# Attentional factorization machine with pairwise attention scores, linear term and sigmoid

A Trainium2 kernel in raw Bass, and a series of changes to it. Each change is traced through the code, then its result is given.

The batch of 2048 runs as 32 fills of 64 samples, and each fill has 16 rounds of pairwise field products. The gpsimd queue gathers embedding rows into two alternating `rows` buffers, and the tensor engine transposes them into PSUM, where the scalar engine copies them to `V`. The vector engine forms the products in `X`, the tensor engine applies the attention weights into `Z`, the scalar engine applies ReLU into `H`, and the tensor engine sums scores into `SG`. The vector engine multiplies scores by the masked, `p`-weighted Gram matrices and reduces them into `part`; final matmuls add the linear term and a sigmoid gives the output. Hand-written semaphores order every hand-over between queues, and the two `SG` banks and two `rows` buffers alternate by fill parity.

## The inputs

The reference program's inputs, by name, type and shape:

~~~text
r_x: int32 [32, 2048]
L0_rec_emb_v: float32 [12500, 64]
L0_rec_at_w: float32 [64, 64]
L0_rec_at_b: float32 [64]
L0_rec_at_h: float32 [64, 1]
L0_rec_p: float32 [64, 1]
L0_rec_w0: float32 []
L0_rec_w1: float32 [12500, 1]
~~~

## The kernel

This version passes the check below.

~~~python
import itertools
from contextlib import ExitStack
import concourse.bass as bass
from concourse import mybir
FIELDS, BATCH, EMB, HID, VOCAB = 32, 2048, 64, 64, 12500
QUARTERS = 4
NB = BATCH // QUARTERS
NM = NB // QUARTERS
FILL_M = 4
FILLS = NM // FILL_M
GROUP = FILL_M * QUARTERS
TILES = 2 * FILL_M
GATHERS = 2 * TILES
STEPS = FIELDS // 4
ROUNDS = 2 * STEPS
COLS = GROUP * FIELDS
ORDER = [(s, g) for s in range(STEPS) for g in range(2)]
FIRST_ORDER = [(s, g) for g in range(2) for s in range(STEPS // 2)] + ORDER[ROUNDS // 2:]
TURN_BEFORE = 8
SCORED_AFTER = {3: (-1, (6, 7)), 7: (0, (0, 1)), 11: (0, (2, 3)), 15: (0, (4, 5))}
LAST_STEPS = (6, 7)
X_SLOTS, H_SLOTS, Z_SLOTS = 4, 4, 3
ROW = EMB + 1
EMB_AT, W1_AT = (1, 0), (0, EMB)
JOINT = EMB + 2
RUN = 8
CHUNKS = VOCAB // (128 * RUN)
MAIN = 128 * RUN * CHUNKS
TAIL_RUN = 4
TAIL = (VOCAB - MAIN) // TAIL_RUN
PLAIN_FILLS = 3
HALF_CHUNKS = ((0, CHUNKS // 2), (CHUNKS // 2, CHUNKS))
def segments(s):
    n = FIELDS - 1 - 2 * s
    return [(s, FIELDS - n, n, 0), (STEPS * 2 - 1 - s, n, FIELDS - n, GROUP * n)]
def z_slot(r):
    return (r if r < TURN_BEFORE else r + 1) % Z_SLOTS
TURN_SLOT = TURN_BEFORE % Z_SLOTS
def z_before(r):
    if r == 2:
        return -3
    if r < 2:
        return r - 2
    return r - 2 if TURN_BEFORE <= r < TURN_BEFORE + 2 else r - 3
def afm_kernel(nc, r_x, emb_v, at_w, at_b, at_h, p, w0, w1, out):
    fp32, bf16 = mybir.dt.float32, mybir.dt.bfloat16
    int32, uint32 = mybir.dt.int32, mybir.dt.uint32
    ALU = mybir.AluOpType
    ACT = mybir.ActivationFunctionType
    AX = mybir.AxisListType
    table = nc.dram_tensor("table", (VOCAB, JOINT), fp32, kind="Internal").ap()
    ctx = ExitStack()
    with ctx:
        def sb(name, shape, dt=fp32):
            return ctx.enter_context(nc.sbuf_tensor(name, shape, dt))
        def ps(name, shape):
            return ctx.enter_context(nc.psum_tensor(name, shape, fp32))
        def sem(name):
            return ctx.enter_context(nc.semaphore(name))
        w_sb = sb("w_sb", [128, HID])
        bias = sb("bias", [128, 1])
        hcol = sb("hcol", [128, 1])
        pcol = sb("pcol", [128, 1])
        pmask = sb("pmask", [128, 2])
        w0_sb = sb("w0_sb", [QUARTERS, 1])
        ident = sb("ident", [128, 128])
        score_w = sb("score_w", [128, FIELDS // 2, FIELDS])
        zeros = sb("zeros", [128, COLS], bf16)
        upper = sb("upper", [128, FIELDS])
        jrow_i = sb("jrow_i", [128, FIELDS], int32)
        prow_i = sb("prow_i", [128, 1], int32)
        bits_i = sb("bits_i", [128, 4], int32)
        row_i = sb("row_i", [128, 1])
        row_q = sb("row_q", [128, 1])
        pick_Q = sb("pick_Q", [128, QUARTERS])
        pick = sb("pick", [128, 2 * QUARTERS - 1])
        idx_raw = sb("idx_raw", [128, NB], int32)
        idx = sb("idx", [128, NB], uint32)
        joint_idx = sb("joint_idx", [128, NB], uint32)
        raw_w1 = sb("raw_w1", [128, CHUNKS, RUN])
        joined = sb("joined", [128, CHUNKS, RUN, JOINT])
        tail = sb("tail", [TAIL, TAIL_RUN, JOINT])
        tail_w1 = sb("tail_w1", [TAIL, TAIL_RUN])
        rows = [sb(f"rows{i}", [128, TILES, 2, ROW]) for i in range(2)]
        V = [sb(f"V{i}", [128, 2 * GROUP, FIELDS]) for i in range(2)]
        pV = sb("pV", [128, 2 * GROUP, 2, 2, FIELDS // 2])
        X = sb("X", [128, X_SLOTS, 2, 2 * COLS])
        H = sb("H", [128, H_SLOTS, 2, 2 * COLS])
        gram = [sb(f"gram{i}", [128, GROUP, FIELDS]) for i in range(2)]
        prod = sb("prod", [128, GROUP, FIELDS])
        idx_wrap, idx_sum = [z[:, :, :].rearrange("p b j -> p (b j)") for z in (gram[0], prod)]
        part = sb("part", [128, FILLS * GROUP])
        w1_all = sb("w1_all", [128, QUARTERS, NM])
        y_sb = sb("y_sb", [QUARTERS, QUARTERS, NM])
        warm = sb("warm", [QUARTERS, 1])
        Z = ps("Z", [128, Z_SLOTS, 2, COLS])
        SG = [ps(f"SG{i}", [128, GROUP, FIELDS]) for i in range(2)]
        logit = Z[0:QUARTERS, 0:2, :, 0:NM].rearrange("a s h m -> a (s h) m")
        idx_loaded = sem("idx_loaded")
        idx_chain = sem("idx_chain")
        idx_ready = sem("idx_ready")
        w1_loaded = sem("w1_loaded")
        joined_loaded = [sem(f"joined_loaded{k}") for k in range(2)]
        tail_loaded = sem("tail_loaded")
        w1_joined = sem("w1_joined")
        w1_cleared = sem("w1_cleared")
        table_stored = sem("table_stored")
        small_loaded = sem("small_loaded")
        iotas_ready = sem("iotas_ready")
        mask_chain = sem("mask_chain")
        consts_ready = sem("consts_ready")
        pmask_ready = sem("pmask_ready")
        score_w_cleared = sem("score_w_cleared")
        ident_cleared = sem("ident_cleared")
        ident_ready = sem("ident_ready")
        w1_first = sem("w1_first")
        first_rows = [sem(f"first_rows{g}") for g in range(2)]
        first_turned = sem("first_turned")
        first_v = sem("first_v")
        second_rows = sem("second_rows")
        rows_gathered = [sem(f"rows_gathered{i}") for i in range(2)]
        rows_turned = sem("rows_turned")
        w1_kept = sem("w1_kept")
        v_ready = sem("v_ready")
        pv_ready = sem("pv_ready")
        x_ready = sem("x_ready")
        z_ready = sem("z_ready")
        hid_ready = sem("hid_ready")
        scored = sem("scored")
        gram_ready = sem("gram_ready")
        gram_masked = sem("gram_masked")
        prod_ready = sem("prod_ready")
        part_ready = sem("part_ready")
        sigmoid_loaded = sem("sigmoid_loaded")
        logit_ready = sem("logit_ready")
        y_ready = sem("y_ready")
        y_stored = sem("y_stored")
        block = ctx.enter_context(nc.Block())
        def over_fills(eng, fill):
            fill(0, 0, True, False)
            with eng.Fori(1, FILLS - 2, 2) as t:
                fill(t, 1, False, False)
                fill(t + 1, 0, False, False)
            fill(FILLS - 1, (FILLS - 1) % 2, False, True)
        def gathered(t, parity):
            return 16 * GATHERS // 2 * (t - parity)
        @block.sync
        def _(sp):
            for q in range(QUARTERS):
                sp.dma_start(idx_raw[q * FIELDS:(q + 1) * FIELDS, :],
                             r_x[:, q * NB:(q + 1) * NB]).then_inc(idx_loaded, 16)
            def chunks(dram, c0, c1):
                return dram[0:MAIN, :].rearrange("(c p r) k -> p c r k", p=128, r=RUN)[:, c0:c1, :, :]
            last_rows = [dram[MAIN:VOCAB, :].rearrange("(p r) k -> p r k", r=TAIL_RUN) for dram in (emb_v, table)]
            sp.dma_start(raw_w1[:, :, :], w1[0:MAIN, :].rearrange("(c p r) o -> p c (r o)", p=128, r=RUN)).then_inc(w1_loaded, 16)
            sp.dma_start(tail_w1[:, :], w1[MAIN:VOCAB, :].rearrange("(p r) o -> p (r o)", r=TAIL_RUN)).then_inc(w1_loaded, 16)
            for g in range(2):
                sp.wait_ge(first_rows[g], 16 * GATHERS // 2)
            sp.dma_start(tail[:, :, 1:1 + EMB], last_rows[0]).then_inc(tail_loaded, 16)
            for k, (c0, c1) in enumerate(HALF_CHUNKS):
                for c in range(c0, c1):
                    sp.dma_start(joined[:, c, :, 1:1 + EMB], chunks(emb_v, c, c + 1)[:, 0, :, :]).then_inc(joined_loaded[k], 16)
            sp.wait_ge(w1_joined, 4)
            sp.wait_ge(tail_loaded, 16)
            sp.dma_start(last_rows[1], tail[:, :, :]).then_inc(table_stored, 16)
            for k, (c0, c1) in enumerate(HALF_CHUNKS):
                sp.wait_ge(joined_loaded[k], 16 * (c1 - c0))
                sp.dma_start(chunks(table, c0, c1), joined[:, c0:c1, :, :]).then_inc(table_stored, 16)
            sp.wait_ge(y_ready, 1)
            sp.dma_start(out.rearrange("(q a m) o -> a q (m o)", q=QUARTERS, a=QUARTERS), y_sb[:, :, :]).then_inc(y_stored, 16)
            sp.wait_ge(y_stored, 16)
        @block.gpsimd
        def _(pool):
            nc.gpsimd.iota(prow_i[:, :], pattern=[[0, 1]], base=0, channel_multiplier=1)
            nc.gpsimd.iota(jrow_i[:, :], pattern=[[1, FIELDS]], base=0, channel_multiplier=0).then_inc(iotas_ready, 1)
            nc.gpsimd.memset(ident[:, :], 0.0).then_inc(ident_cleared, 1)
            pool.wait_ge(ident_cleared, 1)
            nc.gpsimd.affine_select(out=ident[:, :], in_=ident[:, :], compare_op=ALU.not_equal, fill=1.0, base=0,
                                    pattern=[[-1, 128]], channel_multiplier=1).then_inc(ident_ready, 1)
            flat = table.rearrange("v (k o) -> (v k) o", o=1)
            def gather(t):
                joint = t >= PLAIN_FILLS
                source, at_rows = (flat, joint_idx) if joint else (emb_v, idx)
                for g in range(2):
                    for m in range(FILL_M):
                        for half in range(2):
                            col = (2 * half + g) * NM + t * FILL_M + m
                            c0, c1 = (0, ROW) if joint else (EMB_AT[half], EMB_AT[half] + EMB)
                            arrived = first_rows[g] if t == 0 else second_rows if t == 1 else rows_gathered[t % 2]
                            pool.indirect_dma_start(out=rows[t % 2][:, g * FILL_M + m, half, c0:c1], out_offset=None,
                                                    in_=source,
                                                    in_offset=bass.IndirectOffsetOnAxis(ap=at_rows[:, col:col + 1], axis=0)
                                                    ).then_inc(arrived, 16)
            plain_w1 = iter([(Q, n) for n in range(PLAIN_FILLS * FILL_M) for Q in range(QUARTERS)])
            def gather_w1(k):
                for Q, n in itertools.islice(plain_w1, k):
                    at = bass.IndirectOffsetOnAxis(ap=idx[:, Q * NM + n:Q * NM + n + 1], axis=0)
                    pool.indirect_dma_start(out=w1_all[:, Q, n:n + 1], out_offset=None, in_=w1,
                                            in_offset=at).then_inc(w1_first, 16)
            for half in range(2):
                nc.gpsimd.memset(rows[0][:, :, half, W1_AT[half]], 0.0).then_inc(w1_cleared, 1)
            pool.wait_ge(idx_ready, 1)
            gather(0)
            pool.wait_ge(w1_loaded, 32)
            for c in (0, 1 + EMB):
                nc.gpsimd.tensor_copy(joined[:, :, :, c], raw_w1[:, :, :]).then_inc(w1_joined, 1)
                nc.gpsimd.tensor_copy(tail[:, :, c], tail_w1[:, :]).then_inc(w1_joined, 1)
            pool.wait_ge(idx_ready, 2)
            gather(1)
            pool.wait_ge(first_turned, 2)
            gather(2)
            pool.wait_ge(rows_turned, 1)
            pool.wait_ge(idx_ready, 4)
            pool.wait_ge(table_stored, 16 * 3)
            gather(3)
            for t in range(4, FILLS):
                pool.wait_ge(rows_turned, t - 2)
                pool.wait_ge(w1_kept, 2 * (t - 3))
                gather(t)
                gather_w1(1)
            gather_w1(PLAIN_FILLS * GATHERS)
        @block.vector
        def _(dve):
            dve.wait_ge(idx_loaded, 16 * QUARTERS)
            for k, (m0, m1) in enumerate(((0, FILL_M), (FILL_M, NM))):
                raws, wrap, total, ok = [z[:, :].rearrange("p (a m) -> p a m", a=QUARTERS)[:, :, m0:m1]
                                         for z in (idx_raw, idx_wrap, idx_sum, idx)]
                nc.vector.tensor_scalar(wrap, raws, 0.0, float(VOCAB), ALU.is_lt, ALU.mult).then_inc(idx_chain, 1)
                dve.wait_ge(idx_chain, 2 * k + 1)
                nc.vector.tensor_tensor(total, raws, wrap, ALU.add).then_inc(idx_chain, 1)
                dve.wait_ge(idx_chain, 2 * k + 2)
                nc.vector.tensor_scalar(ok, total, 0.0, float(VOCAB - 1), ALU.max, ALU.min).then_inc(idx_ready, 1)
            dve.wait_ge(idx_ready, 2)
            for half in range(2):
                cols = slice(half * 2 * NM, (half + 1) * 2 * NM)
                nc.vector.tensor_scalar(joint_idx[:, cols], idx[:, cols], float(JOINT), float(half), ALU.mult, ALU.add
                                        ).then_inc(idx_ready, 1)
            nc.vector.memset(zeros[:, :], 0.0)
            nc.vector.memset(score_w[:, :, :], 0.0).then_inc(score_w_cleared, 1)
            nc.vector.memset(pick[:, :], 0.0).then_inc(mask_chain, 1)
            dve.wait_ge(iotas_ready, 1)
            dve.wait_ge(mask_chain, 1)
            nc.vector.memset(pick[:, QUARTERS - 1:QUARTERS], 1.0)
            nc.vector.tensor_scalar(bits_i[:, 0:1], prow_i[:, :], 15, 1, ALU.bitwise_and, ALU.logical_shift_left)
            nc.vector.tensor_scalar(bits_i[:, 1:2], prow_i[:, :], 4, 1, ALU.logical_shift_right, ALU.bitwise_and)
            nc.vector.tensor_scalar(bits_i[:, 2:3], prow_i[:, :], 4, 2, ALU.logical_shift_right, ALU.bitwise_and)
            nc.vector.tensor_scalar(bits_i[:, 3:4], prow_i[:, :], 6, None, ALU.logical_shift_right).then_inc(mask_chain, 1)
            dve.wait_ge(mask_chain, 2)
            nc.vector.tensor_tensor(row_i[:, :], bits_i[:, 0:1], bits_i[:, 1:2], ALU.add)
            nc.vector.tensor_tensor(row_q[:, :], bits_i[:, 2:3], bits_i[:, 3:4], ALU.add).then_inc(mask_chain, 1)
            dve.wait_ge(mask_chain, 3)
            nc.vector.tensor_scalar(upper[:, :], jrow_i[:, :], row_i[:, :], None, ALU.is_gt)
            nc.vector.tensor_scalar(pick_Q[:, :], jrow_i[:, 0:QUARTERS], row_q[:, :], None, ALU.is_equal).then_inc(mask_chain, 1)
            nc.vector.memset(pmask[:, :], 0.0).then_inc(mask_chain, 1)
            dve.wait_ge(small_loaded, 16 * 9)
            dve.wait_ge(score_w_cleared, 1)
            for half in range(2):
                rng = slice(64 * half, 64 * half + 64)
                for slot in range(FIELDS // 2):
                    c = half * (FIELDS // 2) + slot
                    last = nc.vector.tensor_copy(score_w[rng, slot, c:c + 1], hcol[rng, :])
            last.then_inc(consts_ready, 1)
            dve.wait_ge(mask_chain, 5)
            for half in range(2):
                rng = slice(64 * half, 64 * half + 64)
                last = nc.vector.tensor_copy(pmask[rng, half:half + 1], pcol[rng, :])
            last.then_inc(pmask_ready, 1)
            def mask_gram(t, parity):
                dve.wait_ge(gram_ready, t + 1)
                shape = [128, GROUP, FIELDS - 1]
                nc.vector.tensor_tensor(gram[parity][:, :, 1:FIELDS], SG[parity][:, :, 1:FIELDS],
                                        upper[:, 1:FIELDS].unsqueeze(1).to_broadcast(shape), ALU.mult
                                        ).then_inc(gram_masked, 1)
            def weigh(t, parity):
                dve.wait_ge(gram_masked, t + 1)
                dve.wait_ge(scored, STEPS * (t + 1))
                nc.vector.tensor_tensor(prod[:, :, 1:FIELDS], SG[parity][:, :, 1:FIELDS], gram[parity][:, :, 1:FIELDS],
                                        ALU.mult).then_inc(prod_ready, 1)
            def sum_pairs(t):
                dve.wait_ge(prod_ready, t + 1)
                nc.vector.tensor_reduce(part[:, bass.ds(t * GROUP, GROUP)], prod[:, :, 1:FIELDS], AX.X, ALU.add
                                        ).then_inc(part_ready, 1)
            def products(t, parity, first, last):
                if not first:
                    dve.wait_ge(v_ready, t)
                for r, (s, g) in enumerate(FIRST_ORDER if first else ORDER):
                    if first and r in (0, STEPS // 2):
                        dve.wait_ge(first_v, g + 1)
                    if r == 8:
                        mask_gram(t, parity)
                    if r == 10 and not first:
                        weigh(t - 1, 1 - parity)
                    if r == 12 and not first:
                        sum_pairs(t - 1)
                    if not first:
                        dve.wait_ge(z_ready, ROUNDS * t + r - 2 * X_SLOTS + 1)
                    elif s >= X_SLOTS:
                        dve.wait_ge(z_ready, FIRST_ORDER.index((s - X_SLOTS, g)) + 1)
                    for slot, j0, nj, c0 in segments(s):
                        shape = [128, 2, GROUP, nj]
                        b0, x0 = g * GROUP, g * COLS + c0
                        vj = V[parity][:, b0:b0 + GROUP, j0:FIELDS].unsqueeze(1).to_broadcast(shape)
                        vi = V[parity][:, b0:b0 + GROUP, 2 * slot:2 * slot + 2].rearrange("p b c -> p c b")
                        xo = X[:, s % X_SLOTS, :, x0:x0 + GROUP * nj].rearrange("p c (b j) -> p c b j", j=nj)
                        last_one = nc.vector.tensor_tensor(xo, vj, vi.unsqueeze(3).to_broadcast(shape), ALU.mult)
                    last_one.then_inc(x_ready, 1)
            over_fills(dve, products)
            weigh(FILLS - 1, (FILLS - 1) % 2)
            sum_pairs(FILLS - 1)
        @block.scalar
        def _(act):
            def keep_v(t, parity):
                act.wait_ge(rows_turned, t)
                if not (isinstance(t, int) and t == 1):
                    act.wait_ge(x_ready, ROUNDS * (t - 1))
                    act.wait_ge(gram_ready, t - 1)
                nc.scalar.copy(V[parity][:, :, :], Z[:, TURN_SLOT, :, :].rearrange("p g (b f) -> p (g b) f", f=FIELDS)
                               ).then_inc(v_ready, 1)
            def keep_pv(t, parity, half):
                if isinstance(t, int) and t == 0:
                    act.wait_ge(first_v, 2)
                    act.wait_ge(pmask_ready, 1)
                else:
                    act.wait_ge(v_ready, t)
                    act.wait_ge(gram_ready, t)
                nc.scalar.activation(pV[:, :, half, :, :], V[parity][:, :, :].rearrange("p b (i c) -> p b c i", c=2),
                                     ACT.Copy, scale=pmask[:, half:half + 1]).then_inc(pv_ready, 1)
            def keep_w1(t, parity):
                for half in range(2):
                    src = rows[parity][:, :, half, W1_AT[half]].rearrange("p (g m) -> p g m", g=2)
                    nc.scalar.copy(w1_all[:, 2 * half:2 * half + 2, bass.ds(t * FILL_M, FILL_M)], src
                                   ).then_inc(w1_kept, 1)
            for half in range(2):
                lo, hi = half * 64, half * 64 + 64
                nc.scalar.dma_start(pcol[lo:hi, :], p).then_inc(small_loaded, 16)
                nc.scalar.dma_start(bias[lo:hi, :], at_b.rearrange("(h o) -> h o", o=1)).then_inc(small_loaded, 16)
                nc.scalar.dma_start(hcol[lo:hi, :], at_h).then_inc(small_loaded, 16)
            nc.scalar.dma_start(w0_sb[:, :], w0.to_broadcast([QUARTERS, 1])).then_inc(small_loaded, 16)
            for half in range(2):
                nc.scalar.dma_start(w_sb[64 * half:64 * half + 64, :], at_w).then_inc(small_loaded, 16)
            act.wait_ge(small_loaded, 16 * 9)
            act.wait_ge(w1_cleared, 2)
            nc.scalar.activation(warm[:, :], w0_sb[:, :], ACT.Sigmoid).then_inc(sigmoid_loaded, 1)
            def first_keep_v(g):
                act.wait_ge(first_turned, g + 1)
                nc.scalar.copy(V[0][:, g * GROUP:(g + 1) * GROUP, :], SG[1][:, :, :]).then_inc(first_v, 1)
            first_keep_v(0)
            def relus(t, parity, first, last):
                for r in range(ROUNDS):
                    if not last and not first:
                        if r == 8:
                            keep_v(t + 1, 1 - parity)
                        if r == 10:
                            keep_pv(t + 1, 1 - parity, 0)
                        if r == 12:
                            keep_w1(t + 1, 1 - parity)
                        if r == 14:
                            keep_pv(t + 1, 1 - parity, 1)
                    if first and r == STEPS // 2:
                        first_keep_v(1)
                        for half in range(2):
                            keep_pv(0, 0, half)
                    act.wait_ge(z_ready, ROUNDS * t + r + 1)
                    s, g = (FIRST_ORDER if first else ORDER)[r]
                    if g == 0 and (not first or s >= H_SLOTS):
                        act.wait_ge(scored, STEPS * t + s - H_SLOTS + 1)
                    nc.scalar.activation(H[:, s % H_SLOTS, :, COLS * g:COLS * g + COLS], Z[:, z_slot(r), :, :], ACT.Relu,
                                         bias=bias[:, 0:1]).then_inc(hid_ready, 1)
                if first:
                    keep_v(1, 1)
                    for half in range(2):
                        keep_pv(1, 1, half)
            over_fills(act, relus)
            act.wait_ge(logit_ready, 1)
            nc.scalar.activation(y_sb[:, :, :], logit,
                                 ACT.Sigmoid, bias=w0_sb[:, 0:1]).then_inc(y_ready, 1)
        @block.tensor
        def _(pe):
            def turn(t, parity):
                if isinstance(t, int) and t == 1:
                    pe.wait_ge(second_rows, 16 * GATHERS)
                else:
                    pe.wait_ge(rows_gathered[parity], gathered(t, parity))
                embs = rows[parity][:, :, :, :].rearrange("p t h k -> p t (h k)")
                for g in range(2):
                    for m in range(FILL_M):
                        last = nc.tensor.transpose(Z[:, TURN_SLOT, g, 128 * m:128 * m + 128],
                                                   embs[:, g * FILL_M + m, 1:1 + 2 * EMB], ident[:, :])
                last.then_inc(rows_turned, 1)
            def first_turn(g):
                pe.wait_ge(first_rows[g], 16 * GATHERS // 2)
                if g == 1:
                    pe.wait_ge(first_v, 1)
                embs = rows[0][:, :, :, :].rearrange("p t h k -> p t (h k)")
                banked = SG[1][:, :, :].rearrange("p b f -> p (b f)")
                for m in range(FILL_M):
                    last = nc.tensor.transpose(banked[:, 128 * m:128 * m + 128],
                                               embs[:, g * FILL_M + m, 1:1 + 2 * EMB], ident[:, :])
                last.then_inc(first_turned, 1)
            def keep_busy(n):
                for _ in range(n):
                    nc.tensor.matmul(SG[0][0:32, :, :], zeros[:, 0:32], zeros[:, :].rearrange("p (b j) -> p b j", j=FIELDS),
                                     start=True, stop=True)
            def hidden(t, r, first, last):
                pe.wait_ge(x_ready, ROUNDS * t + r + 1)
                if r == TURN_BEFORE + 2 and not first and not last:
                    pe.wait_ge(v_ready, t + 1)
                elif not first or r >= Z_SLOTS:
                    pe.wait_ge(hid_ready, ROUNDS * t + z_before(r) + 1)
                pe.nop(nofuse=True)
                s, g = (FIRST_ORDER if first else ORDER)[r]
                for half in range(2):
                    k = slice(64 * half, 64 * half + 64)
                    for par in range(2):
                        done = nc.tensor.matmul(Z[64 * par:64 * par + 64, z_slot(r), half, :], w_sb[k, :],
                                                X[k, s % X_SLOTS, par, COLS * g:COLS * g + COLS], start=True, stop=True)
                done.then_inc(z_ready, 1)
            def scores(t, parity, s):
                order = FIRST_ORDER if isinstance(t, int) and t == 0 else ORDER
                pe.wait_ge(hid_ready, ROUNDS * t + order.index((s, 1)) + 1)
                if s == 0:
                    pe.wait_ge(gram_masked, t + 1)
                for slot, j0, nj, c0 in segments(s):
                    for g in range(2):
                        for half in range(2):
                            at = 32 * (2 * g + half)
                            hid = H[:, s % H_SLOTS, half, g * COLS + c0:g * COLS + c0 + GROUP * nj]
                            last = nc.tensor.matmul(SG[parity][at:at + 32, :, j0:FIELDS], score_w[:, slot, :],
                                                    hid.rearrange("p (b j) -> p b j", j=nj),
                                                    start=(s == 0 and c0 == 0), stop=(s == STEPS - 1 and c0 > 0),
                                                    skip_group_check=True)
                last.then_inc(scored, 1)
            def grams(t, parity):
                pe.wait_ge(pv_ready, 2 * t + 2)
                if not (isinstance(t, int) and t <= 1):
                    pe.wait_ge(prod_ready, t - 1)
                for b in range(GROUP):
                    for g in range(2):
                        for half in range(2):
                            at = 32 * (2 * g + half)
                            last = nc.tensor.matmul(SG[parity][at:at + 32, b, :],
                                                    pV[:, g * GROUP + b, half, :, :].rearrange("p c i -> p (c i)"),
                                                    V[parity][:, g * GROUP + b, :], start=(b == 0), stop=(b == GROUP - 1),
                                                    skip_group_check=True)
                last.then_inc(gram_ready, 1)
            pe.wait_ge(ident_ready, 1)
            pe.wait_ge(consts_ready, 1)
            pe.wait_ge(small_loaded, 16 * 9)
            first_turn(0)
            keep_busy(8)
            def products(t, parity, first, last):
                for r in range(ROUNDS):
                    if r == TURN_BEFORE and not first and not last:
                        pe.wait_ge(hid_ready, ROUNDS * t + TURN_BEFORE - Z_SLOTS + 1)
                        turn(t + 1, 1 - parity)
                    hidden(t, r, first, last)
                    if first and r == 3:
                        first_turn(1)
                    if first and r == 5:
                        grams(0, 0)
                    if first and r == ROUNDS - 1:
                        pe.wait_ge(hid_ready, ROUNDS - 2)
                        turn(1, 1)
                    if r in SCORED_AFTER:
                        back, steps = SCORED_AFTER[r]
                        for s in steps:
                            if back == 0:
                                scores(t, parity, s)
                            elif not first:
                                scores(t - 1, 1 - parity, s)
                    if r == ROUNDS - 1 and not last:
                        grams(t + 1, 1 - parity)
            def linear_term():
                pe.wait_ge(w1_first, PLAIN_FILLS * 16 * GATHERS)
                pe.wait_ge(w1_kept, 2 * (FILLS - 2))
                pe.wait_ge(hid_ready, ROUNDS * FILLS)
                for Q in range(QUARTERS):
                    for q in range(QUARTERS):
                        rng = slice(32 * q, 32 * q + 32)
                        nc.tensor.matmul(logit[:, q, :], pick[rng, QUARTERS - 1 - Q:2 * QUARTERS - 1 - Q],
                                         w1_all[rng, Q, :], start=(Q == 0), stop=False,
                                         tile_position=(32 * q, 0), skip_group_check=True)
            over_fills(pe, products)
            for s in LAST_STEPS:
                scores(FILLS - 1, (FILLS - 1) % 2, s)
            linear_term()
            by_q = part[:, :].rearrange("p (m q) -> p q m", q=QUARTERS)
            for done, m0, m1 in ((FILLS - 1, 0, NM - FILL_M), (FILLS, NM - FILL_M, NM)):
                pe.wait_ge(part_ready, done)
                for q in range(QUARTERS):
                    last = nc.tensor.matmul(logit[:, q, m0:m1], pick_Q[:, :], by_q[:, q, m0:m1],
                                            start=False, stop=True, skip_group_check=True)
            last.then_inc(logit_ready, 1)
_INS = ["r_x", "L0_rec_emb_v", "L0_rec_at_w", "L0_rec_at_b", "L0_rec_at_h", "L0_rec_p", "L0_rec_w0", "L0_rec_w1"]
def kernel(**inputs):
    import numpy as _np
    import concourse.bacc as _bacc
    from concourse import mybir as _mybir
    from concourse.bass_utils import run_bass_kernel_spmd as _run
    nc = _bacc.Bacc("TRN2", target_bir_lowering=False, num_devices=1)
    arrays, args = {}, []
    for name in _INS:
        a = _np.ascontiguousarray(inputs[name])
        if a.ndim == 0:
            a = a.reshape(1, 1)
        arrays[f"in_{name}_dram"] = a
        args.append(nc.dram_tensor(f"in_{name}_dram", a.shape, _mybir.dt.from_np(a.dtype), kind="ExternalInput").ap())
    out = nc.dram_tensor("out_dram", (BATCH, 1), _mybir.dt.float32, kind="ExternalOutput").ap()
    afm_kernel(nc, *args, out)
    r = _run(nc, [arrays], core_ids=[0])
    return r.results[0]["out_dram"]
~~~

## The check

Each version is built for the chip and then run in the instruction-level simulator with its race detector on. The run must end, and the outputs must be finite and agree with the reference within bounds. A version can fail by a data race (a PSUM bank conflict among them), a semaphore race, a deadlock, NaN or inf, wrong values, a read of memory that it has not written, or a refusal by the build. The simulator fills memory that was never written with NaN and refuses most reads of bytes that still belong to an earlier tile.

## Change 1, to the kernel above

~~~diff
--- before.py
+++ after.py
@@ -73,7 +73,7 @@
         row_i = sb("row_i", [128, 1])
         row_q = sb("row_q", [128, 1])
         pick_Q = sb("pick_Q", [128, QUARTERS])
-        pick = sb("pick", [128, 2 * QUARTERS - 1])
+        pick = sb("pick", [128, QUARTERS, 2 * QUARTERS - 1])
         idx_raw = sb("idx_raw", [128, NB], int32)
         idx = sb("idx", [128, NB], uint32)
         joint_idx = sb("joint_idx", [128, NB], uint32)
@@ -95,7 +95,7 @@
         warm = sb("warm", [QUARTERS, 1])
         Z = ps("Z", [128, Z_SLOTS, 2, COLS])
         SG = [ps(f"SG{i}", [128, GROUP, FIELDS]) for i in range(2)]
-        logit = Z[0:QUARTERS, 0:2, :, 0:NM].rearrange("a s h m -> a (s h) m")
+        logit = SG[0][0:QUARTERS, :, :].rearrange("a b j -> a (b j)")
         idx_loaded = sem("idx_loaded")
         idx_chain = sem("idx_chain")
         idx_ready = sem("idx_ready")
@@ -372,7 +372,7 @@
                         keep_pv(1, 1, half)
             over_fills(act, relus)
             act.wait_ge(logit_ready, 1)
-            nc.scalar.activation(y_sb[:, :, :], logit,
+            nc.scalar.activation(y_sb[:, :, :].rearrange("a q m -> a m q"), logit.rearrange("a (m q) -> a m q", q=QUARTERS),
                                  ACT.Sigmoid, bias=w0_sb[:, 0:1]).then_inc(y_ready, 1)
         @block.tensor
         def _(pe):
@@ -471,25 +471,23 @@
                     if r == ROUNDS - 1 and not last:
                         grams(t + 1, 1 - parity)
             def linear_term():
+                pe.wait_ge(prod_ready, FILLS - 1)
                 pe.wait_ge(w1_first, PLAIN_FILLS * 16 * GATHERS)
                 pe.wait_ge(w1_kept, 2 * (FILLS - 2))
-                pe.wait_ge(hid_ready, ROUNDS * FILLS)
-                for Q in range(QUARTERS):
-                    for q in range(QUARTERS):
-                        rng = slice(32 * q, 32 * q + 32)
-                        nc.tensor.matmul(logit[:, q, :], pick[rng, QUARTERS - 1 - Q:2 * QUARTERS - 1 - Q],
-                                         w1_all[rng, Q, :], start=(Q == 0), stop=False,
-                                         tile_position=(32 * q, 0), skip_group_check=True)
+                by_q = logit.rearrange("a (m q) -> a q m", q=QUARTERS)
+                for q in range(QUARTERS):
+                    for Q in range(QUARTERS):
+                        nc.tensor.matmul(by_q[:, q, :], pick[:, q, QUARTERS - 1 - Q:2 * QUARTERS - 1 - Q],
+                                         w1_all[:, Q, :], start=(q == 0 and Q == 0), stop=False,
+                                         skip_group_check=True)
             over_fills(pe, products)
+            linear_term()
             for s in LAST_STEPS:
                 scores(FILLS - 1, (FILLS - 1) % 2, s)
-            linear_term()
-            by_q = part[:, :].rearrange("p (m q) -> p q m", q=QUARTERS)
-            for done, m0, m1 in ((FILLS - 1, 0, NM - FILL_M), (FILLS, NM - FILL_M, NM)):
+            for done, c0, c1 in ((FILLS - 1, 0, GROUP * (FILLS - 1)), (FILLS, GROUP * (FILLS - 1), GROUP * FILLS)):
                 pe.wait_ge(part_ready, done)
-                for q in range(QUARTERS):
-                    last = nc.tensor.matmul(logit[:, q, m0:m1], pick_Q[:, :], by_q[:, q, m0:m1],
-                                            start=False, stop=True, skip_group_check=True)
+                last = nc.tensor.matmul(logit[:, c0:c1], pick_Q[:, :], part[:, c0:c1],
+                                        start=False, stop=True, skip_group_check=True)
             last.then_inc(logit_ready, 1)
 _INS = ["r_x", "L0_rec_emb_v", "L0_rec_at_w", "L0_rec_at_b", "L0_rec_at_h", "L0_rec_p", "L0_rec_w0", "L0_rec_w1"]
 def kernel(**inputs):
~~~

The change declares `pick` with a third axis over quarters, moves `logit` from `Z` into `SG[0]`, and contracts `linear_term` over all 128 partitions ahead of the `LAST_STEPS` scores. Two things are to be checked: whether the fill of `pick` leaves each `pick[:, q, :]` with ones only on quarter `q`'s partitions at column `QUARTERS - 1`, and whether `prod_ready` at `FILLS - 1` covers every earlier use of `SG[0]`.

`pick` is now [128, 4, 7], and the diff leaves both of its memsets as they were. `nc.vector.memset(pick[:, :], 0.0)` still covers all three axes. In `nc.vector.memset(pick[:, QUARTERS - 1:QUARTERS], 1.0)` the second index used to name column 3. It now selects plane 3, with all seven columns on all 128 partitions. Planes 0 to 2 therefore hold only zeros, and plane 3 holds only ones.

`SG[0]` serves the even fills, the last of which is fill 30. `weigh(30, 0)` reads it after `mask_gram(30, 0)` and raises `prod_ready` to 31, which is `FILLS - 1`. Fill 31 uses `SG[1]`. This place holds.

In `linear_term` the matmuls for q = 0, 1 and 2 leave zero in their columns. For q = 3 every slice of `pick` is all ones, so each of the four `logit` rows receives the sum of `w1_all` over all 128 partitions and all four Q. Batch rows 1536 to 2047 get other samples' weights and the remaining rows lose their linear term, so the outputs are wrong.

Verdict: it gives wrong values.

Result: the version gave wrong values.

~~~text
output 0 (2048, 1): relative error 8.438e-01 (under 2e-2 is asked for); farthest at (1543, 0): 1.0 for 4.729697601868207e-27
~~~

## Change 2, to the kernel above

~~~diff
--- before.py
+++ after.py
@@ -73,7 +73,7 @@
         row_i = sb("row_i", [128, 1])
         row_q = sb("row_q", [128, 1])
         pick_Q = sb("pick_Q", [128, QUARTERS])
-        pick = sb("pick", [128, 2 * QUARTERS - 1])
+        pick = sb("pick", [128, QUARTERS, 2 * QUARTERS - 1])
         idx_raw = sb("idx_raw", [128, NB], int32)
         idx = sb("idx", [128, NB], uint32)
         joint_idx = sb("joint_idx", [128, NB], uint32)
@@ -95,7 +95,7 @@
         warm = sb("warm", [QUARTERS, 1])
         Z = ps("Z", [128, Z_SLOTS, 2, COLS])
         SG = [ps(f"SG{i}", [128, GROUP, FIELDS]) for i in range(2)]
-        logit = Z[0:QUARTERS, 0:2, :, 0:NM].rearrange("a s h m -> a (s h) m")
+        logit = SG[0][0:QUARTERS, :, :].rearrange("a b j -> a (b j)")
         idx_loaded = sem("idx_loaded")
         idx_chain = sem("idx_chain")
         idx_ready = sem("idx_ready")
@@ -237,10 +237,11 @@
                                         ).then_inc(idx_ready, 1)
             nc.vector.memset(zeros[:, :], 0.0)
             nc.vector.memset(score_w[:, :, :], 0.0).then_inc(score_w_cleared, 1)
-            nc.vector.memset(pick[:, :], 0.0).then_inc(mask_chain, 1)
+            nc.vector.memset(pick[:, :, :], 0.0).then_inc(mask_chain, 1)
             dve.wait_ge(iotas_ready, 1)
             dve.wait_ge(mask_chain, 1)
-            nc.vector.memset(pick[:, QUARTERS - 1:QUARTERS], 1.0)
+            for Q in range(QUARTERS):
+                nc.vector.memset(pick[32 * Q:32 * Q + 32, Q, QUARTERS - 1:QUARTERS], 1.0)
             nc.vector.tensor_scalar(bits_i[:, 0:1], prow_i[:, :], 15, 1, ALU.bitwise_and, ALU.logical_shift_left)
             nc.vector.tensor_scalar(bits_i[:, 1:2], prow_i[:, :], 4, 1, ALU.logical_shift_right, ALU.bitwise_and)
             nc.vector.tensor_scalar(bits_i[:, 2:3], prow_i[:, :], 4, 2, ALU.logical_shift_right, ALU.bitwise_and)
@@ -372,7 +373,7 @@
                         keep_pv(1, 1, half)
             over_fills(act, relus)
             act.wait_ge(logit_ready, 1)
-            nc.scalar.activation(y_sb[:, :, :], logit,
+            nc.scalar.activation(y_sb[:, :, :].rearrange("a q m -> a m q"), logit.rearrange("a (m q) -> a m q", q=QUARTERS),
                                  ACT.Sigmoid, bias=w0_sb[:, 0:1]).then_inc(y_ready, 1)
         @block.tensor
         def _(pe):
@@ -471,25 +472,23 @@
                     if r == ROUNDS - 1 and not last:
                         grams(t + 1, 1 - parity)
             def linear_term():
+                pe.wait_ge(prod_ready, FILLS - 1)
                 pe.wait_ge(w1_first, PLAIN_FILLS * 16 * GATHERS)
                 pe.wait_ge(w1_kept, 2 * (FILLS - 2))
-                pe.wait_ge(hid_ready, ROUNDS * FILLS)
-                for Q in range(QUARTERS):
-                    for q in range(QUARTERS):
-                        rng = slice(32 * q, 32 * q + 32)
-                        nc.tensor.matmul(logit[:, q, :], pick[rng, QUARTERS - 1 - Q:2 * QUARTERS - 1 - Q],
-                                         w1_all[rng, Q, :], start=(Q == 0), stop=False,
-                                         tile_position=(32 * q, 0), skip_group_check=True)
+                by_q = logit.rearrange("a (m q) -> a q m", q=QUARTERS)
+                for q in range(QUARTERS):
+                    for Q in range(QUARTERS):
+                        nc.tensor.matmul(by_q[:, q, :], pick[:, q, QUARTERS - 1 - Q:2 * QUARTERS - 1 - Q],
+                                         w1_all[:, Q, :], start=(q == 0 and Q == 0), stop=False,
+                                         skip_group_check=True)
             over_fills(pe, products)
+            linear_term()
             for s in LAST_STEPS:
                 scores(FILLS - 1, (FILLS - 1) % 2, s)
-            linear_term()
-            by_q = part[:, :].rearrange("p (m q) -> p q m", q=QUARTERS)
-            for done, m0, m1 in ((FILLS - 1, 0, NM - FILL_M), (FILLS, NM - FILL_M, NM)):
+            for done, c0, c1 in ((FILLS - 1, 0, GROUP * (FILLS - 1)), (FILLS, GROUP * (FILLS - 1), GROUP * FILLS)):
                 pe.wait_ge(part_ready, done)
-                for q in range(QUARTERS):
-                    last = nc.tensor.matmul(logit[:, q, m0:m1], pick_Q[:, :], by_q[:, q, m0:m1],
-                                            start=False, stop=True, skip_group_check=True)
+                last = nc.tensor.matmul(logit[:, c0:c1], pick_Q[:, :], part[:, c0:c1],
+                                        start=False, stop=True, skip_group_check=True)
             last.then_inc(logit_ready, 1)
 _INS = ["r_x", "L0_rec_emb_v", "L0_rec_at_w", "L0_rec_at_b", "L0_rec_at_h", "L0_rec_p", "L0_rec_w0", "L0_rec_w1"]
 def kernel(**inputs):
~~~

The change gives `pick` one masked plane per quarter with matching memsets, places `logit` in `SG[0]`, and runs `linear_term` over all partitions before the `LAST_STEPS` scores. Two things are to be checked: whether every read of `SG[0]` is finished once `prod_ready` reaches `FILLS - 1`, and whether the single `start` at `q == 0 and Q == 0` makes each `logit` column begin from a fresh value.

`SG[0]` serves the even fills, the last of which is fill 30. Its readers sit on the vector queue: `mask_gram(30, 0)` raises `gram_masked` to 31, and `weigh(30, 0)` waits for that and for `scored` at 248, reads the bank and raises `prod_ready` to 31. `linear_term` waits for exactly 31. Fill 31 and the `LAST_STEPS` scores use `SG[1]`, another 2 KiB bank, so no fill's read of `SG[0]` is left.

The first matmul writes partitions 0 to 3 at columns 0, 4, ..., 508. The Trainium skill's page "PSUM — Partial Sum Buffer" states that a starting matmul clears the written-bits of the whole bank in the quadrants it writes, and that a strided output sets bits only on its own columns. The first matmul of q = 1, 2 and 3 thus overwrites, and later Q add.

Each memset puts ones on partitions 32Q to 32Q + 31 of plane Q, so the slice from column 3 - Q selects row Q. `part` holds sample m of quarter q at column 4m + q, as `logit` does, and both sigmoid operands are [4, 128, 4].

Verdict: it passes the check.

Result: the version passed the check.

## Change 3, on top of change 2

~~~diff
--- before.py
+++ after.py
@@ -340,7 +340,6 @@
             for half in range(2):
                 nc.scalar.dma_start(w_sb[64 * half:64 * half + 64, :], at_w).then_inc(small_loaded, 16)
             act.wait_ge(small_loaded, 16 * 9)
-            act.wait_ge(w1_cleared, 2)
             nc.scalar.activation(warm[:, :], w0_sb[:, :], ACT.Sigmoid).then_inc(sigmoid_loaded, 1)
             def first_keep_v(g):
                 act.wait_ge(first_turned, g + 1)
~~~

The change removes the scalar queue's wait on `w1_cleared` before the `warm` activation. Two things are to be checked: whether `keep_w1` for fill 2 reads the `W1_AT` columns of `rows[0]` only after the gpsimd memsets of them by some remaining chain of semaphores, and whether `gather(4)` writes those same columns only after the memsets by such a chain.

`W1_AT = (0, EMB)`, so the two gpsimd memsets write column 0 of half 0 and column 64 of half 1 in `rows[0]`. The deleted line was the only wait on `w1_cleared`. Fills 0 and 2 lie below `PLAIN_FILLS`, so their gathers skip these columns, and `keep_w1(2, 0)` reads what the memsets left. It runs in fill 1. What reaches it from gpsimd is `iotas_ready` and `ident_ready`, raised before the memsets, and the DMA counts of gathers 0 to 2. The Trainium skill's "GPSIMD Engine Reference" states that one Pool instruction does not hold back the next across cores, and gpsimd passes no wait that covers these memsets before it issues gathers 0 to 2, so the completion of these gathers does not prove here that the memsets have finished.

`gather(4)` follows the wait on `table_stored` at 48. Those stores wait for four `w1_joined` copies, queued behind the memsets on cores that each work in order. This place holds.

The half 0 copy of `keep_w1(2, 0)` is thus unordered against the half 0 memset: a data race on `rows[0]`. A chip's output would not suffer, because `gather_w1` later overwrites those entries of `w1_all`.

Verdict: it fails with a data race.

Result: the version failed with a data race.

~~~text
RaceCondition: Single-core race (core 0)
READ(rows0) without proper synchronization with prior op WRITE(rows0) which is Pool instruction #10, but this READ is only synchronized with Pool instructions through #9.
Prior Instruction I-92 :  PL Memset out=[dt.float32@rows0_set:[[1040, 128], [130, 8]]] mode=Const constant=0  update:S[w1_cleared]++1
Current Instruction I-2371 : ACT TensorCopy out=[dt.float32@w1_all_set:R[Activation_tmp_2376][[512, 128], [128, 2], [1, 4]]] in=[dt.float32@rows0_set:[[1040, 128], [130, 8]]]  update:S[w1_kept]++1
~~~

## Change 4, to the kernel above

~~~diff
--- before.py
+++ after.py
@@ -29,6 +29,7 @@
 TAIL_RUN = 4
 TAIL = (VOCAB - MAIN) // TAIL_RUN
 PLAIN_FILLS = 3
+PACE, PACED_FROM, PACED_EVERY = 2, 12, 4
 HALF_CHUNKS = ((0, CHUNKS // 2), (CHUNKS // 2, CHUNKS))
 def segments(s):
     n = FIELDS - 1 - 2 * s
@@ -178,11 +179,13 @@
             nc.gpsimd.affine_select(out=ident[:, :], in_=ident[:, :], compare_op=ALU.not_equal, fill=1.0, base=0,
                                     pattern=[[-1, 128]], channel_multiplier=1).then_inc(ident_ready, 1)
             flat = table.rearrange("v (k o) -> (v k) o", o=1)
-            def gather(t):
+            def gather(t, paced=False):
                 joint = t >= PLAIN_FILLS
                 source, at_rows = (flat, joint_idx) if joint else (emb_v, idx)
                 for g in range(2):
                     for m in range(FILL_M):
+                        if paced and m % PACE == 0:
+                            pool.wait_ge(z_ready, ROUNDS * (t - 3) + PACED_FROM + PACED_EVERY * (FILL_M * g + m) // PACE)
                         for half in range(2):
                             col = (2 * half + g) * NM + t * FILL_M + m
                             c0, c1 = (0, ROW) if joint else (EMB_AT[half], EMB_AT[half] + EMB)
@@ -216,7 +219,7 @@
             for t in range(4, FILLS):
                 pool.wait_ge(rows_turned, t - 2)
                 pool.wait_ge(w1_kept, 2 * (t - 3))
-                gather(t)
+                gather(t, paced=True)
                 gather_w1(1)
             gather_w1(PLAIN_FILLS * GATHERS)
         @block.vector
~~~

The change makes the gpsimd queue wait on `z_ready` before every second `m` of each `gather` from fill 4 on, spreading the gathers over the tensor engine's rounds. Two things are to be checked: whether each `z_ready` threshold is reached without the tensor engine first needing the rows that `gather(t)` still holds back, and whether `rows_gathered` still reaches its full count for each `turn`.

With `PACE` at 2, the waits fall at m = 0 and m = 2 of each g, so `FILL_M * g + m` takes 0, 2, 4 and 6. The thresholds are 16(t - 3) + 12, + 16, + 20 and + 24; the last equals 16(t - 2) + 8, which `hidden(t - 2, 7, ...)` delivers. The tensor engine first needs the rows of `gather(t)` in `turn(t, ...)`, before round 8 of fill t - 1, when `z_ready` already stands at 16(t - 1) + 8. Of the turns, reaching round 7 of fill t - 2 takes only `turn(t - 2)` and earlier ones, whose gathers stand ahead on the gpsimd queue. At t = 31 the largest threshold is 472 out of 512. No circle forms.

The wait stands in the `m` loop outside the `half` loop, so each gather still issues 2 * 4 * 2 = 16 DMAs of 16, or 256 counts. `gathered(t, parity)` asks for 128(t - parity): 256 for fills 2 and 3, 512 for fills 4 and 5. The waits on `rows_turned` and `w1_kept` still precede each paced gather, so the buffer is free when it is refilled.

Verdict: it passes the check.

Result: the version passed the check.
